# A change to a kernel

A Trainium2 kernel in Tile. Each change is traced through the code before it is run; then its result is given, and at the end why.

## The inputs

From the reference program:

~~~python
kernel_name = 'mk_conv_attn_hybrid_d4_conv_nhwc96_4543e3'
~~~

The reference program's inputs, by name, type and shape:

~~~text
x: float32 [4, 64, 64, 96]
L0_conv_in_proj_w: float32 [384, 96]
L0_conv_conv_w: float32 [192, 1, 3, 3]
L0_conv_conv_b: float32 [192]
L0_conv_x_proj_w: float32 [4, 38, 192]
L0_conv_dt_w: float32 [4, 192, 6]
L0_conv_dt_b: float32 [4, 192]
L0_conv_A_logs: float32 [768, 16]
L0_conv_Ds: float32 [768]
L0_conv_ln_w: float32 [192]
L0_conv_ln_b: float32 [192]
L0_conv_out_proj_w: float32 [96, 192]
L1_conv_in_proj_w: float32 [384, 96]
L1_conv_conv_w: float32 [192, 1, 3, 3]
L1_conv_conv_b: float32 [192]
L1_conv_x_proj_weight: float32 [4, 38, 192]
L1_conv_dt_projs_weight: float32 [4, 192, 6]
L1_conv_dt_projs_bias: float32 [4, 192]
L1_conv_A_logs: float32 [768, 16]
L1_conv_Ds: float32 [768]
L1_conv_ln_gamma: float32 [192]
L1_conv_ln_beta: float32 [192]
L1_conv_out_proj_w: float32 [96, 192]
L2_attn_Wqkv: float32 [96, 288]
L2_attn_bqkv: float32 [288]
L2_attn_Wff: float32 [96, 96]
L2_attn_bff: float32 [96]
L2_ffn_W1: float32 [384, 96]
L2_ffn_b1: float32 [384]
L2_ffn_W2: float32 [96, 384]
L2_ffn_b2: float32 [96]
L3_attn_Wqkv: float32 [96, 288]
L3_attn_bqkv: float32 [288]
L3_attn_Wff: float32 [96, 96]
L3_attn_bff: float32 [96]
L3_ffn_W1: float32 [384, 96]
L3_ffn_b1: float32 [384]
L3_ffn_W2: float32 [96, 384]
L3_ffn_b2: float32 [96]
~~~

## The kernel

This version passes the check below. Parts that the changes do not touch are left out, as marked.

~~~python
from contextlib import ExitStack
import concourse.bass as bass
import concourse.tile as tile
from concourse import mybir
from concourse.masks import make_identity
from concourse._compat import with_exitstack
F32 = mybir.dt.float32
F16 = mybir.dt.float16
BF16 = mybir.dt.bfloat16
F8 = mybir.dt.float8e5
AF = mybir.ActivationFunctionType
ALU = mybir.AluOpType
C = 96
D = 192
N = 16
R = 6
K = 4
HW = 64
L = HW * HW
T = 512
NT = L // T
TB = 1024
NTB = L // TB
J = 3
NG = 2
GN = N // NG
MANUAL = {mybir.EngineType.PE, mybir.EngineType.DVE, mybir.EngineType.Activation, mybir.EngineType.Pool}
POOL_N = (1, 4, 7, 10, 13)
@with_exitstack
def kernel_body(ctx: ExitStack, tc: tile.TileContext, ins, out, layers=(0, 1, 2, 3)):
    nc = tc.nc
    NB = out.shape[0]
    wp = ctx.enter_context(tc.tile_pool(name="wp", bufs=1))
    sp = ctx.enter_context(tc.tile_pool(name="sp", bufs=1))
    ps = ctx.enter_context(tc.tile_pool(name="ps", bufs=1, space=bass.MemoryType.PSUM))
    dr = ctx.enter_context(tc.tile_pool(name="dr", bufs=1, space=bass.MemoryType.DRAM))
    def st(shape, dtype, tag, bufs, name=None):
        return sp.tile(shape, dtype, tag=tag, name=name or tag, bufs=bufs)
    def psB():
        return ps.tile([128, TB], F32, tag="psB", name="psB", bufs=2)
    def psY():
        return ps.tile([128, TB], F32, tag="psY", name="psY", bufs=1)
    def psM(shape):
        return ps.tile(shape, F32, tag="psM", name="psM", bufs=2)
    def rep(shape, name):
        return st(shape, F32, "rep", 11, name)
    def flow(shape, name, dtype=F32):
        return st(shape, dtype, "flow", 6, name)
    def part(shape, name):
        return st(shape, F32, "part", 4, name)
    def wide(shape, name):
        return st(shape, F32, "wide", 4, name)
    def thin(shape, name):
        return st(shape, F32, "thin", 3, name)
    def small(shape, name, dtype=F32):
        return st(shape, dtype, name, 2, name)
    ident = wp.tile([128, 128], F32, tag="ident", name="ident")
    make_identity(nc, ident)
    mhalf = wp.tile([128, 32], F32, tag="mhalf", name="mhalf")
    nc.vector.memset(mhalf, -0.5)
    gmat = wp.tile([C, C], F32, tag="gmat", name="gmat")
    nc.sync.dma_start(gmat, ins["c_gmat"])
    hmask = wp.tile([C, C], F32, tag="hmask", name="hmask")
# ... lines 64 to 68 left out
    sel = wp.tile([96, N, 128], BF16, tag="sel", name="sel")
# ... lines 70 to 75 left out
    fold = wp.tile([128, 64], F32, tag="fold", name="fold")
    nc.vector.tensor_add(fold, ident[:, 0:64], ident[:, 64:128])
    def per_channel(name, cols, src, tag):
        t = wp.tile([128, J, cols], F32, tag=tag, name=tag)
        for i in range(2):
            nc.sync.dma_start(t[64 * i : 64 * i + 64], src.rearrange("(j c) k -> c j k", c=64))
        return t
    def scan_weights(li):
        p = f"L{li}_"
        a = wp.tile([128, K, J, N // 2], F32, tag=p + "a", name=p + "a")
# ... lines 86 to 93 left out
        nc.vector.tensor_scalar_mul(a, a, -1.0)
        return {"a": a, "dtb": per_channel("dtb", K, ins[p + "dtb"], p + "dtb")}
    W = {li: scan_weights(li) for li in layers if li < 2}
    def conv_weights(li):
        p = f"L{li}_"
        w = {"cb": per_channel("cb", 1, ins[p + "cb"], p + "cb")}
        wf = w["wf"] = st([C, 9, D], F32, "wf", 1)
        nc.sync.dma_start(wf, ins[p + "cw"].partition_broadcast(C))
        wx = thin([C, D], "wx")
        nc.sync.dma_start(wx, ins[p + "win"][:, 0:D])
        nc.vector.tensor_mul(wf, wf, wx.unsqueeze(1).broadcast_to([C, 9, D]))
        wz = w["wz"] = st([C, D], F32, "wz", 1)
        nc.sync.dma_start(wz, ins[p + "win"][:, D:])
        return w
    def tail_weights(li):
        p = f"L{li}_"
        lnw, lnb, ds = (per_channel(n, m, ins[p + n], p + n) for n, m in (("lnw", 1), ("lnb", 1), ("ds", K)))
        ow = st([128, J, C], F32, "w1", 1, "ow")
        dsum = small([128, J, 1], "dsum")
        dg = st([128, J, 128], F32, "dg", 1)
        for i in range(2):
            nc.sync.dma_start(ow[64 * i : 64 * i + 64], ins[p + "ow"].rearrange("(j c) o -> c j o", c=64))
        nc.vector.reduce_sum(dsum, ds, axis=mybir.AxisListType.X)
        for j in range(J):
            nc.vector.tensor_scalar_mul(dg[:, j, :], ident, dsum[:, j, :])
        return {"ow": ow, "lnw": lnw, "lnb": lnb, "dg": dg}
    def mlp_weights():
        at = [li for li in layers if li >= 2]
        n = len(at)
        ff = st([C + 1, n, C], F32, "w1", 1, "ff")
        w1 = st([C, n, 4 * C], F8, "wz", 1, "w1q")
        w2 = st([128, n, 3, C], F8, "dg", 1, "w2q")
        b1f = small([128, n, 3], "b1f")
        b2f = st([128, n, C], F32, "dtw", 1, "b2f")
        def quantized(q, src, shape):
            t = wide(shape, "wq")
            nc.sync.dma_start(t, src)
            nc.vector.tensor_copy(q, t, saturate=False)
        qkv = st([C + 1, n, 3 * C], F32, "wf", 1, "qkv")
        for a, li in enumerate(at):
            p = f"L{li}_"
            for t, name in ((qkv, "qkv"), (ff, "ff")):
                nc.sync.dma_start(t[0:C, a], ins[p + "w" + name])
                nc.sync.dma_start(t[C : C + 1, a], ins[p + "b" + name])
            quantized(w1[:, a], ins[p + "w1"], [C, 4 * C])
            quantized(w2[:, a], ins[p + "w2"].rearrange("(m p) c -> p m c", p=128), [128, 3, C])
            b1 = small([128, 3], "b1q", F8)
            quantized(b1, ins[p + "b1"], [128, 3])
            nc.vector.tensor_copy(b1f[:, a], b1)
            b2 = small([128, C], "b2q", F8)
            quantized(b2, ins[p + "b2"].partition_broadcast(128), [128, C])
            nc.vector.tensor_copy(b2f[:, a], b2)
        return {li: {"qkv": qkv[:, a], "ff": ff[:, a], "w1": w1[:, a], "w2": w2[:, a], "b1f": b1f[:, a], "b2f": b2f[:, a]}
                for a, li in enumerate(at)}
    def rsqrt(var, n, m, eps):
        t = small([n, m], f"rs{m}")
        nc.vector.tensor_scalar_add(t, var, eps)
        r = small([n, m], f"rstd{m}")
        nc.gpsimd.tensor_tensor(r, t, mhalf[0:n, 0:m], ALU.pow)
        return r
    MORE = 2
    eps = wp.tile([128, 1], F32, tag="eps", name="eps")
    nc.vector.memset(eps, 1e-5)
    def conv_pieces(w, xin, xc, zg, done):
        norms = []
        for i in range(2):
            stats = small([C, NT, 6], "gst")
            for t in range(NT):
                xb = thin([C, T], "xb")
                nc.sync.dma_start(xb, xin[i][:, t * T : (t + 1) * T])
                if t:
                    yield False
                nc.vector.bn_stats(stats[:, t, :], xb)
            mv = small([C, 2], "gmv")
            nc.vector.bn_aggr(mv, stats)
            yield False
            pm = psM([C, 1])
            nc.tensor.matmul(pm, gmat, mv[:, 0:1], start=True, stop=True)
            yield True
            mean = small([C, 1], "gmean")
            nc.vector.tensor_copy(mean, pm)
            dev = small([C, 1], "gdev")
            nc.vector.tensor_sub(dev, mv[:, 0:1], mean)
            nc.vector.tensor_mul(dev, dev, dev)
            nc.vector.tensor_add(dev, dev, mv[:, 1:2])
            yield False
            pv = psM([C, 1])
            nc.tensor.matmul(pv, gmat, dev, start=True, stop=True)
            yield True
            t = small([C, 1], "grs")
# ... lines 184 to 208 left out
        for t in range(NT):
            pads, coming = coming, None
            yield False
            for i in range(2):
                nc.scalar.activation(pads[i][1], pads[i][1], AF.Identity, bias=norms[i][1], scale=norms[i][0])
            yield False
            for j in range(J):
                px = psM([128, T])
                for tap in range(9):
                    for i in range(2):
                        nc.tensor.matmul(
                            px[64 * i : 64 * i + 64], w["wf"][:, tap, 64 * j : 64 * j + 64],
                            pads[i][0][:, tap // 3 : tap // 3 + rows, tap % 3 : tap % 3 + HW],
                            start=(tap == 0), stop=(tap == 8),
                        )
                    yield MORE if tap < 8 else True
                xo = thin([128, T], "xo")
                nc.scalar.activation(xo, px, AF.Silu, bias=w["cb"][:, j, :])
                pz = psM([128, T])
                for i in range(2):
                    nc.tensor.matmul(
                        pz[64 * i : 64 * i + 64], w["wz"][:, 64 * j : 64 * j + 64],
                        pads[i][0][:, 1 : 1 + rows, 1 : 1 + HW], start=True, stop=True,
                    )
                zo = thin([128, T], "zo")
                nc.scalar.activation(zo, pz, AF.Silu)
                nc.sync.dma_start(xc[:, j, t * T : (t + 1) * T], xo)
                nc.sync.dma_start(zg[:, j, t * T : (t + 1) * T], zo)
                if j == J - 1 and t + 1 < NT:
                    coming = load(t + 1)
                if j == J - 1:
                    done[0] += 1
                yield False
    def tail_pieces(w, y, xc, zg, xin, xout, wide=wide, thin=thin, psM=psM):
        U = 256
        for t in range(L // U):
            tt = slice(t * U, (t + 1) * U)
            yu, xu, yt, zu = (wide([128, J, U], n) for n in ("yu", "xu", "yt", "zu"))
            yt = yt.rearrange("p j (q c) -> p (j q c)", q=2).rearrange("p (q i j c) -> p q i j c", q=2, i=2, j=J)
            yn = yu.rearrange("p j c -> p (j c)").rearrange("p (q j i c) -> p q j i c", q=2, j=J, i=2)
            nc.sync.dma_start(yu, y[:, :, tt])
            nc.sync.dma_start(xu, xc[:, :, tt])
            nc.sync.dma_start(zu, zg[:, :, tt])
            yield False
            yield False
            stats = small([128, 2, 2, 6], "yst")
            def statistics(q):
                for i in range(2):
                    nc.vector.bn_stats(stats[:, q, i, :], yt[:, q, i].rearrange("p j c -> p (j c)"))
            for q in range(2):
                tok = slice(q * 128, (q + 1) * 128)
                pt = psM([128, 2, D])
                for j in range(J):
                    o = pt[:, :, 64 * j : 64 * j + 64]
                    nc.tensor.matmul(o, yu[:, j, tok], ident, start=True, stop=False)
                    nc.tensor.matmul(o, xu[:, j, tok], w["dg"][:, j, :], start=False, stop=True)
                yield True
                nc.scalar.copy(yt[:, q], pt.rearrange("p i (j c) -> p i j c", j=J))
                if q:
                    statistics(0)
            yield False
            statistics(1)
            mv = small([128, 4, 2], "ymv")
# ... lines 272 to 284 left out
            def normalize(q):
                for i in range(2):
                    c = 2 * q + i
                    nc.scalar.activation(
                        yn[:, q, :, i, :], yt[:, q, i], AF.Identity, bias=nb[:, c : c + 1], scale=rstd[:, c : c + 1]
                    )
            normalize(0)
            for q in range(2):
                tok = slice(q * 128, (q + 1) * 128)
                at = slice(t * U + q * 128, t * U + (q + 1) * 128)
                xr = thin([C, 2, 128], "xr")
                for i in range(2):
                    nc.sync.dma_start(xr[:, i, :], xin[i][:, at])
                yield False
                pn = psM([128, J, 128])
                for j in range(J):
                    nc.tensor.transpose(pn[:, j, :], yn[:, q, j].rearrange("p i c -> p (i c)"), ident)
                yield True
                for j in range(J):
                    nc.scalar.activation(
                        pn[:, j, :], pn[:, j, :], AF.Identity, bias=w["lnb"][:, j, :], scale=w["lnw"][:, j, :]
                    )
                yield True
                yield True
                gt = thin([128, J, 128], "gt")
                nc.vector.tensor_mul(gt, pn, zu[:, :, tok])
                if q == 0:
                    normalize(1)
                yield True
                xo = thin([C, 2, 128], "xn")
                for i in range(2):
                    half = slice(64 * i, 64 * i + 64)
                    po = psM([C, 128])
                    nc.tensor.matmul(po, ident[0:C, 0:C], xr[:, i, :], start=True, stop=False)
                    for j in range(J):
                        nc.tensor.matmul(po, w["ow"][half, j, :], gt[half, j, :], start=False, stop=(j == J - 1))
                    yield True
                    nc.scalar.copy(xo[:, i, :], po)
                    nc.sync.dma_start(xout[i][:, at], xo[:, i, :])
            yield False
    def pieces(li, k, t):
        if li == 0:
            if k in (0, 2):
                tt = t if k == 0 else NTB - 1 - t
                img = lambda v: v[:, tt * TB : (tt + 1) * TB]
                view = lambda v: v if k == 0 else v[:, ::-1]
                return img, [(view, lambda o: o)], lambda py, v: [
                    (py[:, s * T : (s + 1) * T], view(v)[:, s * T : (s + 1) * T]) for s in range(2)
                ]
            cols = TB // HW
            tt = t if k == 1 else NTB - 1 - t
            img = lambda v: v.rearrange("p (h w) -> p h w", w=HW)[:, :, tt * cols : (tt + 1) * cols]
            def view(v):
                v = v.rearrange("p h w -> p w h")
                return v if k == 1 else v[:, ::-1, ::-1]
            return img, [(view, lambda o: o.rearrange("p (w h) -> p w h", h=HW))], lambda py, v: [
                (py[:, s * T : (s + 1) * T], view(v)[:, s * cols // 2 : (s + 1) * cols // 2]) for s in range(2)
            ]
        img = lambda v: v[:, t * TB : (t + 1) * TB]
        if k == 0:
            return img, [(lambda v: v, lambda o: o)], None
        s = 1 << k
        n = TB // (s * HW)
        def by_row(r):
            return (
                lambda v: v.rearrange("p (a i b j) -> p i a b j", i=s, j=s, b=HW // s)[:, r],
                lambda o: o.rearrange("p (a b i j) -> p i a b j", i=s, j=s, b=HW // s)[:, r],
            )
        def by_band(a):
            return (
                lambda v: v.rearrange("p (a i b j) -> p a b i j", i=s, j=s, b=HW // s)[:, a],
                lambda o: o.rearrange("p (a b i j) -> p a b i j", i=s, j=s, b=HW // s)[:, a],
            )
        def resumed(py, v):
            v = v.rearrange("p (a i b j) -> p a b i j", i=s, j=s, b=HW // s)
            return [(py[:, a * TB // n : (a + 1) * TB // n], v[:, a]) for a in range(n)]
        return img, [by_row(r) for r in range(s)] if s < n else [by_band(a) for a in range(n)], resumed
    def imaged(li, k, v):
        return v.rearrange("p (h w) -> p h w", h=HW) if li == 0 and k in (1, 3) else v
    def prepare(ph, k, t):
        li = phases[ph][0]
        img, views, resumed = pieces(li, k, t)
        p = {"views": views, "img": img, "resumed": resumed, "dus": [None] * J, "deltas": [None] * J}
        xs, deltas = [], []
        halves = [slice(s * T, (s + 1) * T) for s in range(2)]
        raws, pps, cuts, rests, pds = [], [], [], [], []
        held = {}
        def weights():
            if t == 0:
                xp = st([128, J, 76], F32, "xp", 1)
                nc.sync.dma_start(xp, ins[f"L{li}_xp"][k])
                dtw = st([76, J, 128], F32, "dtw", 1)
                nc.sync.dma_start(dtw[64:76], ins[f"L{li}_dtw"][k])
                order[0] = (xp, dtw)
        def load(j):
            if k == 0:
                xs.append(st([128, TB], F32, "xs", 3))
                nc.sync.dma_start(xs[j], img(xcd[ph][:, j, :]))
                return
            r = imaged(li, k, st([128, TB], F32, "delta", 3, "xraw"))
            nc.sync.dma_start(r, img(xcd[ph][:, j, :]))
            raws.append(r)
        def permute(j):
            xs.append(st([128, TB], F32, "xs", 3))
            for src, dst in views:
                nc.scalar.copy(dst(xs[j]), src(raws[j]))
        def project(s, j):
            if j == 0:
                pps.append(psM([76, T]))
            nc.tensor.matmul(
                pps[s], order[0][0][:, j, :], xs[j][:, halves[s]], start=(j == 0), stop=(j == J - 1)
            )
        def cut0(s):
            if s == 0:
                p["parts"] = st([96, TB], BF16, "spB", 2)
                p["bc"] = dr.tile([4 * N, TB], F32, tag="bc", name="bc", bufs=2)
            cuts.append(st([2 * N, 3, T], BF16, "cut", 1))
            rests.append(thin([76, T], "proj"))
            nc.scalar.copy(rests[s], pps[s])
            nc.scalar.copy(cuts[s][:, 0, :], pps[s][0 : 2 * N])
            nc.sync.dma_start(p["bc"][:, halves[s]], rests[s][0 : 4 * N])
        def cut1(s):
            held["rest"] = st([2 * N, T], F32, "rest", 1)
            nc.vector.tensor_sub(held["rest"], pps[s][0 : 2 * N], cuts[s][:, 0, :])
        def cut2(s):
            nc.scalar.copy(cuts[s][:, 1, :], held["rest"])
        def cut3(s):
            nc.gpsimd.tensor_sub(cuts[s][:, 2, :], held["rest"], cuts[s][:, 1, :])
            for q in range(3):
                nc.sync.dma_start(p["parts"][32 * q : 32 * q + 32, halves[s]], cuts[s][:, q, :])
        def steps(s, j):
            pds.append(psM([128, T]))
            nc.tensor.matmul(
                pds[-1], order[0][1][64:76, j, :], rests[s][64:76], start=True, stop=True
            )
        def biased(s, j):
            if s == 0:
                deltas.append(st([128, TB], F32, "delta", 3))
            nc.scalar.activation(
                deltas[j][:, halves[s]], pds[J * s + j], AF.Identity, bias=W[li]["dtb"][:, j, k : k + 1]
            )
        def softplus():
            for j in range(J):
                nc.scalar.activation(deltas[j], deltas[j], AF.Softplus)
        def inputs(j):
            nc.gpsimd.tensor_mul(xs[j], deltas[j], xs[j])
        def twice(j):
            for key, of in (("deltas", deltas), ("dus", xs)):
                p[key][j] = [st([128, TB], F32, "dup", 12, key[:-1]) for _ in range(2)]
                for i in range(2):
                    for h in range(2):
                        nc.sync.dma_start(p[key][j][i][64 * h : 64 * h + 64], of[j][64 * i : 64 * i + 64])
        plan = {}
        def at(place, what, *arg):
            plan.setdefault(place, []).append((what, *arg))
# ... lines 440 to 458 left out
    def rows_of(at, g):
        first = (at * NG + g) * J * GN
        out = []
        for n in range(g * GN, (g + 1) * GN):
            for v in (0, 1):
                if v or n in POOL_N:
                    out.append((first + n - g * GN - (7 if v else 9), at, v, n))
        return sorted(out)
    def spread(task):
        _, at, v, n = task
        r = reps[at, v, n] = rep([128, TB], "crep" if v else "brep")
        row = 2 * N * v + N * (n % 2) + n - n % 2
        for h in range(2):
            nc.sync.dma_start(r[64 * h : 64 * h + 64], made[at]["bc"][row + h].partition_broadcast(64))
    def begin(i):
        at, g, j, n = tiles[i]
        f = flow([128, TB + 1], "f")
        pb = psB()
        if n in POOL_N:
            nc.gpsimd.tensor_mul(f[:, 1:], made[at]["dus"][j][n % 2], reps[at, 0, n])
        else:
            decays(i, f[:, 1:])
        scanned[i] = (pb, f)
    def row(i):
        at, g, j, n = tiles[i]
        if n not in POOL_N:
            for s in range(2):
                ss = slice(s * T, (s + 1) * T)
                nc.tensor.matmul(
                    scanned[i][0][:, ss], sel[:, n, :], made[at]["parts"][:, ss], start=True, stop=True
                )
    def decays(i, out):
        at, g, j, n = tiles[i]
        ph, k, t = blocks[at]
        nc.scalar.activation(
            out, made[at]["deltas"][j][n % 2], AF.Exp, scale=W[phases[ph][0]]["a"][:, k, j, n // 2 : n // 2 + 1]
        )
    def product(i):
        at, g, j, n = tiles[i]
        if n not in POOL_N:
            nc.vector.tensor_mul(scanned[i][0], scanned[i][0], made[at]["dus"][j][n % 2])
    def scan(i):
        at, g, j, n = tiles[i]
# ... lines 502 to 512 left out
    def weigh(i):
        at, g, j, n = tiles[i]
        f = scanned[i][1]
        nc.gpsimd.tensor_mul(f[:, 0:TB], f[:, 1:], reps[at, 1, n])
    def recall(i):
        at, g, j, n = tiles[i]
        ph, k, t = blocks[at]
        if k:
            sums[at, j] = imaged(phases[ph][0], k, part([128, TB], "yold"))
            nc.sync.dma_start(sums[at, j], made[at]["img"](yd[ph][:, j, :]))
    def resume(i):
        at, g, j, n = tiles[i]
        py = sums[at, g, j] = psY()
# ... lines 526 to 530 left out
        else:
            parts = [(py[:, s * T : (s + 1) * T], old[:, s * T : (s + 1) * T]) for s in range(2)]
        banks = len(parts) * T // TB
        for m, (o, v) in enumerate(parts):
            nc.tensor.matmul(o, ident, v, start=(m % banks == 0), stop=False)
    def gather(i):
        at, g, j, n = tiles[i]
        py = sums[at, g, j]
        two = [scanned.pop(e)[1] for e in (i - 1, i)]
        fresh = g == 0 and blocks[at][1] == 0 and n == 1
        for s in range(2):
            ss = slice(s * T, (s + 1) * T)
            for e in range(2):
                nc.tensor.matmul(
                    py[64 * e : 64 * e + 64, ss], fold, two[e][:, ss],
                    start=fresh, stop=(n == g * GN + GN - 1),
                )
    def flush(i):
        at, g, j, n = tiles[i]
        ph, k, t = blocks[at]
        py = sums.pop((at, g, j))
        if g < NG - 1:
            sums[at, j] = part([128, TB], "ysum")
            nc.scalar.copy(sums[at, j], py)
            return
        yb = imaged(phases[ph][0], k, part([128, TB], "ynew"))
        for src, dst in made[at]["views"]:
            nc.scalar.copy(src(yb), dst(py))
        nc.sync.dma_start(made[at]["img"](yd[ph][:, j, :]), yb)
    def token_norm(xt):
        mv = small([128, 32, 2], "tmv")
        for q in range(32):
            ts = small([128, 6], "tst")
            nc.vector.bn_stats(ts, xt[q // 8][:, q % 8, :])
            nc.vector.bn_aggr(mv[:, q, :], ts)
        return mv, rsqrt(mv[:, :, 1], 128, 32, 1e-5)
    def normed_block(xt, t, mv, rstd):
        pn = psB()[0:C, 0:T]
        for q in range(4):
            a = 4 * t + q
            tn = thin([128, C], "tn")
            nc.vector.tensor_scalar(
                tn, xt[t // 2][:, a % 8, :], mv[:, a, 0:1], rstd[:, a : a + 1], ALU.subtract, ALU.mult
            )
            nc.tensor.transpose(pn[:, q * 128 : (q + 1) * 128], tn, ident)
        return pn
    def attention(li, xt):
        w = W[li]
        mv, rstd = token_norm(xt)
        tnT = [st([C + 1, TB], F32, "dup", 12, "tnT") for _ in range(NTB)]
        for tn in tnT:
            nc.gpsimd.memset(tn[C : C + 1, :], 1.0)
        pkv = psY()[0:C, 0:C]
        for t in range(NT):
            pn = normed_block(xt, t, mv, rstd)
            tn = tnT[t // 2][:, t % 2 * T : t % 2 * T + T]
            nc.scalar.copy(tn[0:C], pn)
            for q in range(4):
                a = 4 * t + q
                pk = psM([128, 2 * C])
                nc.tensor.matmul(pk, tn[:, q * 128 : (q + 1) * 128], w["qkv"][:, C:], start=True, stop=True)
                kv = flow([128, 2 * C], "kv")
                nc.scalar.copy(kv, pk)
                nc.tensor.matmul(pkv, kv[:, 0:C], kv[:, C:], start=(a == 0), stop=(a == 31))
        kvm = thin([C, C], "kvm")
        nc.vector.tensor_mul(kvm, pkv, hmask)
        for t in range(NT):
            pq = psB()[0:C, 0:T]
            nc.tensor.matmul(pq, w["qkv"][:, 0:C], tnT[t // 2][:, t % 2 * T : t % 2 * T + T], start=True, stop=True)
            qT = flow([C, T], "qT")
            nc.scalar.copy(qT, pq)
            pv = psM([C, T])
            nc.tensor.matmul(pv, kvm, qT, start=True, stop=True)
            yT = flow([C + 1, T], "yT")
            nc.gpsimd.memset(yT[C : C + 1, :], 1.0)
            nc.scalar.copy(yT[0:C, :], pv)
            po = psM([128, 4, 128])
            for q in range(4):
                nc.tensor.matmul(po[:, q, 0:C], yT[:, q * 128 : (q + 1) * 128], w["ff"], start=True, stop=True)
            xb = xt[t // 2][:, t % 2 * 4 : t % 2 * 4 + 4, :]
            nc.vector.tensor_add(xb, po[:, :, 0:C], xb)
    def feed_forward(li, xt):
        w = W[li]
        mv, rstd = token_norm(xt)
        for t in range(NT):
            pn = normed_block(xt, t, mv, rstd)
            tq = st([C, T], F8, "delta", 3, "tq")
            nc.vector.tensor_copy(tq, pn, saturate=False)
            hq = st([128, 3, T], F8, "delta", 3, "hq")
            for m in range(3):
                ph = psM([128, T])
                nc.tensor.matmul(ph, w["w1"][:, m * 128 : (m + 1) * 128], tq, start=True, stop=True)
                h16 = flow([128, T], "h16", F16)
                nc.scalar.copy(h16, ph)
                r16 = flow([128, T], "r16", F16)
                nc.vector.tensor_scalar(r16, h16, w["b1f"][:, m : m + 1], 0.0, ALU.add, ALU.max)
                nc.vector.tensor_copy(hq[:, m, :], r16, saturate=False)
            po = psY()[:, 0:T].rearrange("p (q c) -> p q c", c=128)
            for q in range(4):
                for m in range(3):
                    nc.tensor.matmul(
                        po[:, q, 0:C], hq[:, m, q * 128 : (q + 1) * 128], w["w2"][:, m, :],
                        start=(m == 0), stop=(m == 2),
                    )
            o16 = st([128, 4, C], F16, "xs", 3, "o16")
            nc.scalar.copy(o16, po[:, :, 0:C])
            ob = st([128, 4, C], F16, "xs", 3, "ob")
            nc.vector.tensor_add(ob, o16, w["b2f"].unsqueeze(1).broadcast_to([128, 4, C]))
            xb = xt[t // 2][:, t % 2 * 4 : t % 2 * 4 + 4, :]
            nc.vector.tensor_add(xb, ob, xb)
    pairs = NB // 2
    phases = [(li, pair) for li in (0, 1) if li in layers for pair in range(pairs)]
    xcd, zgd, yd = (
        [dr.tile([128, J, L], F32, tag=f"{n}{ph}", name=f"{n}{ph}") for ph in range(len(phases))]
        for n in ("xcd", "zgd", "yd")
    )
    xd = {(li, b): dr.tile([C, L], F32, tag=f"xd{li}{b}", name=f"xd{li}{b}") for li in (0, 1) for b in range(NB)}
    xof = {b: ins["x"][b] for b in range(NB)}
    xins = []
    for li, pair in phases:
        two = (2 * pair, 2 * pair + 1)
        xins.append([xof[b] for b in two])
        xof.update({b: xd[li, b] for b in two})
    done = [[0] for _ in phases]
    cw, tw = {}, {}
    def conv(ph):
        li = phases[ph][0]
        if li not in cw:
            cw[li] = conv_weights(li)
        yield from conv_pieces(cw[li], xins[ph], xcd[ph], zgd[ph], done[ph])
    def tail(ph, **slots):
        li, pair = phases[ph]
        if li not in tw:
            tw[li] = tail_weights(li)
        yield from tail_pieces(
            tw[li], yd[ph], xcd[ph], zgd[ph], xins[ph], [xd[li, 2 * pair + i] for i in range(2)], **slots
        )
    def behind(ph):
        if ph == 0:
            yield from convs[0]
        if ph + 1 < len(phases) and ph == 0:
            yield from conv(1)
        if ph > 0:
            yield from tail(ph - 1)
            if ph + 1 < len(phases):
                yield from conv(ph + 1)
    blocks = [(ph, k, t) for ph in range(len(phases)) for k in range(K) for t in range(NTB)]
    tiles = [(at, g, j, n) for at in range(len(blocks)) for g in range(NG) for j in range(J)
             for n in range(g * GN, (g + 1) * GN)]
    per = NG * J * GN
    made, reps, sums, states, scanned, order = {}, {}, {}, {}, {}, [None]
    end = len(tiles)
    with tc.manual_schedule(engines=MANUAL):
        convs = [conv(0)]
        while done[0][0] < TB // T:
            next(convs[0])
        made[0], plan, kept = prepare(*blocks[0])
        for place in sorted(plan):
            for what, *arg in plan[place]:
                what(*arg)
        aside, holds = None, False
        def advance():
            nonlocal aside, holds
            holds = next(aside, None) if aside is not None else None
            if holds is None:
                aside = None
        rows = [row for at in range(len(blocks)) for g in range(NG) for row in rows_of(at, g)]
        for i in range(-9, end + 4):
# ... lines 699 to 719 left out
            if 0 <= i < end:
# ... lines 721 to 725 left out
                if at + 1 < len(blocks):
# ... lines 727 to 730 left out
                    if place == min(plan):
                        need = (t1 + 1) * TB // T if k1 == 0 else NT
                        while done[ph1][0] < need:
                            advance()
                    if place == kept[0]:
                        while holds:
                            advance()
                for what, *arg in plan.get(place, ()):
                    what(*arg)
                if aside is not None and not (plan and place in kept):
                    advance()
                    if holds == MORE and (i % 2 == 0 or done[0][0] < NT):
                        advance()
            if 0 <= i - 2 < end and tiles[i - 2][3] % GN == 0:
                resume(i - 2)
        while aside is not None:
            advance()
    count = [0]
    def bank(shape):
        count[0] += 1
        if count[0] % 2:
            return psM(shape)
        b = psB()[0 : shape[0], 0:T]
        if len(shape) == 2:
            return b[:, 0 : shape[1]]
        return b[:, 0 : shape[1] * shape[2]].rearrange("p (a b) -> p a b", b=shape[2])
    for _ in tail(len(phases) - 1, wide=rep, thin=flow, psM=bank):
        pass
    W.update(mlp_weights())
    for b in range(NB):
        xt = [st([128, 8, C], F32, "dup", 12, "xt") for _ in range(NTB)]
        for t in range(NT):
            xb = rep([C, T], "xb")
            nc.sync.dma_start(xb, xof[b][:, t * T : (t + 1) * T])
            pt = psM([128, 4, 128])
            for q in range(4):
                nc.tensor.transpose(pt[:, q, 0:C], xb[:, q * 128 : (q + 1) * 128], ident[0:C, 0:C])
            nc.scalar.copy(xt[t // 2][:, t % 2 * 4 : t % 2 * 4 + 4, :], pt[:, :, 0:C])
        for li in (2, 3):
            if li in layers:
                attention(li, xt)
                feed_forward(li, xt)
        for t in range(NTB):
            nc.sync.dma_start(out[b, t * TB : (t + 1) * TB].rearrange("(a p) c -> p a c", p=128), xt[t])
def lay_out(inputs):
    import numpy as np
    a = {}
    x = np.asarray(inputs["x"])
    a["x"] = x.transpose(0, 3, 1, 2).reshape(x.shape[0], C, L)
    names = {
        0: ("x_proj_w", "dt_w", "dt_b", "ln_w", "ln_b"),
        1: ("x_proj_weight", "dt_projs_weight", "dt_projs_bias", "ln_gamma", "ln_beta"),
    }
    for li, (xp, dtw, dtb, lnw, lnb) in names.items():
        g = {k: np.asarray(inputs[f"L{li}_conv_{k}"]) for k in
             ("in_proj_w", "conv_w", "conv_b", xp, dtw, dtb, "A_logs", "Ds", lnw, lnb, "out_proj_w")}
        p = f"L{li}_"
        a[p + "win"] = g["in_proj_w"].T
        a[p + "cw"] = g["conv_w"].reshape(D, 9).T
        a[p + "cb"] = g["conv_b"].reshape(D, 1)
        px, pd = g[xp].reshape(K, R + 2 * N, J, 64), g[dtw].reshape(K, J, 64, R)
        both = np.zeros((K, 128, J, 76), np.float32)
        back = np.zeros((K, 12, J, 128), np.float32)
        for i in range(2):
            half = slice(64 * i, 64 * i + 64)
            both[:, half, :, 16 * i : 16 * i + 16] = px[:, R : R + N].transpose(0, 3, 2, 1)
            both[:, half, :, 32 + 16 * i : 48 + 16 * i] = px[:, R + N :].transpose(0, 3, 2, 1)
            both[:, half, :, 64 + R * i : 64 + R * (i + 1)] = px[:, :R].transpose(0, 3, 2, 1)
            back[:, R * i : R * (i + 1), :, half] = pd.transpose(0, 3, 1, 2)
        a[p + "xp"], a[p + "dtw"] = both, back
        a[p + "dtb"] = g[dtb].T
        a[p + "alog"] = g["A_logs"].reshape(K, D, N)
        a[p + "ds"] = g["Ds"].reshape(K, D).T
        a[p + "lnw"] = g[lnw].reshape(D, 1)
        a[p + "lnb"] = g[lnb].reshape(D, 1)
        a[p + "ow"] = g["out_proj_w"].T
    for li in (2, 3):
        p, q = f"L{li}_", f"L{li}_attn_"
        a[p + "wqkv"] = np.asarray(inputs[q + "Wqkv"])
        a[p + "bqkv"] = np.asarray(inputs[q + "bqkv"]).reshape(1, 3 * C)
        a[p + "wff"] = np.asarray(inputs[q + "Wff"])
        a[p + "bff"] = np.asarray(inputs[q + "bff"]).reshape(1, C)
        q = f"L{li}_ffn_"
        a[p + "w1"] = np.asarray(inputs[q + "W1"]).T
        a[p + "b1"] = np.asarray(inputs[q + "b1"]).reshape(3, 128).T
        a[p + "w2"] = np.asarray(inputs[q + "W2"]).T
        a[p + "b2"] = np.asarray(inputs[q + "b2"])
    a["c_gmat"] = np.kron(np.eye(C // 3), np.full((3, 3), 1.0 / 3.0)).astype(np.float32)
    a["c_hmask"] = np.kron(np.eye(C // 16), np.full((16, 16), 0.25)).astype(np.float32)
    return {k: np.ascontiguousarray(v) for k, v in a.items()}
def build(a, layers=(0, 1, 2, 3)):
    import concourse.bacc as bacc
    import numpy as np
    nc = bacc.Bacc("TRN2", target_bir_lowering=False, num_devices=1)
    arrays = {f"in_{k}": v for k, v in a.items()}
    aps = {
        k: nc.dram_tensor(f"in_{k}", v.shape, mybir.dt.from_np(v.dtype), kind="ExternalInput").ap()
        for k, v in a.items()
    }
    out = nc.dram_tensor("out_0", (a["x"].shape[0], L, C), F32, kind="ExternalOutput").ap()
    with tile.TileContext(nc) as tc:
        kernel_body(tc, aps, out, layers=layers)
    return nc, arrays
def kernel(**inputs):
    from concourse.bass_utils import run_bass_kernel_spmd as run
    a = lay_out(inputs)
    nc, arrays = build(a)
    r = run(nc, [arrays], core_ids=[0])
    return r.results[0]["out_0"].reshape(a["x"].shape[0], HW, HW, C)
~~~

## The check

Each version is built for the chip and then run in the instruction-level simulator with its race detector on. The run must end, and the outputs must be finite and agree with the reference within bounds. A version can fail by a data race, a semaphore race, a deadlock, NaN or inf, wrong values, a read of memory that it has not written, or a refusal by the build. The simulator fills memory that was never written with NaN and refuses most reads of bytes that still belong to an earlier tile. Tile gives a tile its slot at its first write; tiles of one tag take their slots in the order in which the code first writes them, while other ready work may be reordered; a deadlock over slots is found when the kernel is built.

## Change 1, to the kernel above

~~~diff
--- before.py
+++ after.py
@@ -120,21 +120,22 @@
     def mlp_weights():
         at = [li for li in layers if li >= 2]
         n = len(at)
-        ff = st([C + 1, n, C], F32, "w1", 1, "ff")
         w1 = st([C, n, 4 * C], F8, "wz", 1, "w1q")
         w2 = st([128, n, 3, C], F8, "dg", 1, "w2q")
         b1f = small([128, n, 3], "b1f")
         b2f = st([128, n, C], F32, "dtw", 1, "b2f")
+        pj = st([C + 1, n, 5 * C + 1], F32, "wf", 1, "pj")
         def quantized(q, src, shape):
             t = wide(shape, "wq")
             nc.sync.dma_start(t, src)
             nc.vector.tensor_copy(q, t, saturate=False)
-        qkv = st([C + 1, n, 3 * C], F32, "wf", 1, "qkv")
         for a, li in enumerate(at):
             p = f"L{li}_"
-            for t, name in ((qkv, "qkv"), (ff, "ff")):
-                nc.sync.dma_start(t[0:C, a], ins[p + "w" + name])
-                nc.sync.dma_start(t[C : C + 1, a], ins[p + "b" + name])
+            nc.sync.dma_start(pj[0:C, a, 0 : 2 * C], ins[p + "wqkv"][:, C:])
+            nc.sync.dma_start(pj[C : C + 1, a, 0 : 2 * C], ins[p + "bqkv"][:, C:])
+            nc.sync.dma_start(pj[:, a, 2 * C : 3 * C + 1], ins[p + "wqt"])
+            nc.sync.dma_start(pj[0:C, a, 3 * C + 1 : 4 * C + 1], ins[p + "wff"])
+            nc.sync.dma_start(pj[C : C + 1, a, 4 * C + 1 :], ins[p + "bff"])
             quantized(w1[:, a], ins[p + "w1"], [C, 4 * C])
             quantized(w2[:, a], ins[p + "w2"].rearrange("(m p) c -> p m c", p=128), [128, 3, C])
             b1 = small([128, 3], "b1q", F8)
@@ -143,14 +144,8 @@
             b2 = small([128, C], "b2q", F8)
             quantized(b2, ins[p + "b2"].partition_broadcast(128), [128, C])
             nc.vector.tensor_copy(b2f[:, a], b2)
-        return {li: {"qkv": qkv[:, a], "ff": ff[:, a], "w1": w1[:, a], "w2": w2[:, a], "b1f": b1f[:, a], "b2f": b2f[:, a]}
+        return {li: {"pj": pj[:, a], "w1": w1[:, a], "w2": w2[:, a], "b1f": b1f[:, a], "b2f": b2f[:, a]}
                 for a, li in enumerate(at)}
-    def rsqrt(var, n, m, eps):
-        t = small([n, m], f"rs{m}")
-        nc.vector.tensor_scalar_add(t, var, eps)
-        r = small([n, m], f"rstd{m}")
-        nc.gpsimd.tensor_tensor(r, t, mhalf[0:n, 0:m], ALU.pow)
-        return r
     MORE = 2
     eps = wp.tile([128, 1], F32, tag="eps", name="eps")
     nc.vector.memset(eps, 1e-5)
@@ -239,7 +234,7 @@
                 if j == J - 1:
                     done[0] += 1
                 yield False
-    def tail_pieces(w, y, xc, zg, xin, xout, wide=wide, thin=thin, psM=psM):
+    def tail_pieces(w, y, xc, zg, xin, xout, tokens, wide=wide, thin=thin, psM=psM):
         U = 256
         for t in range(L // U):
             tt = slice(t * U, (t + 1) * U)
@@ -311,6 +306,21 @@
                 if q == 0:
                     normalize(1)
                 yield True
+                if tokens:
+                    xo = thin([128, 2, C], "xn")
+                    po = psM([128, 2, C])
+                    for i in range(2):
+                        half = slice(64 * i, 64 * i + 64)
+                        nc.tensor.matmul(po[:, i, :], xr[:, i, :], ident[0:C, 0:C], start=True, stop=False)
+                        for j in range(J):
+                            nc.tensor.matmul(
+                                po[:, i, :], gt[half, j, :], w["ow"][half, j, :], start=False, stop=(j == J - 1)
+                            )
+                        yield True
+                    nc.scalar.copy(xo, po)
+                    for i in range(2):
+                        nc.sync.dma_start(xout[i][at], xo[:, i, :])
+                    continue
                 xo = thin([C, 2, 128], "xn")
                 for i in range(2):
                     half = slice(64 * i, 64 * i + 64)
@@ -557,94 +567,128 @@
         for src, dst in made[at]["views"]:
             nc.scalar.copy(src(yb), dst(py))
         nc.sync.dma_start(made[at]["img"](yd[ph][:, j, :]), yb)
-    def token_norm(xt):
-        mv = small([128, 32, 2], "tmv")
-        for q in range(32):
-            ts = small([128, 6], "tst")
-            nc.vector.bn_stats(ts, xt[q // 8][:, q % 8, :])
-            nc.vector.bn_aggr(mv[:, q, :], ts)
-        return mv, rsqrt(mv[:, :, 1], 128, 32, 1e-5)
-    def normed_block(xt, t, mv, rstd):
-        pn = psB()[0:C, 0:T]
-        for q in range(4):
-            a = 4 * t + q
-            tn = thin([128, C], "tn")
-            nc.vector.tensor_scalar(
-                tn, xt[t // 2][:, a % 8, :], mv[:, a, 0:1], rstd[:, a : a + 1], ALU.subtract, ALU.mult
+    Q = TB // 128
+    def normed(xt):
+        ts = small([128, Q, 2, 3], "tst")
+        for q in range(Q):
+            nc.vector.bn_stats(ts[:, q].rearrange("p h s -> p (h s)"), xt[:, q, :])
+        dif, tot, dev, rs, rstd, nb = (small([128, Q], n) for n in ("tdif", "ttot", "tdev", "trs", "trstd", "tnb"))
+        nc.vector.tensor_sub(dif, ts[:, :, 0, 1], ts[:, :, 1, 1])
+        nc.vector.tensor_add(tot, ts[:, :, 0, 1], ts[:, :, 1, 1])
+        nc.vector.tensor_add(dev, ts[:, :, 0, 2], ts[:, :, 1, 2])
+        nc.vector.scalar_tensor_tensor(dif, dif, C / 4, dif, ALU.mult, ALU.mult)
+        nc.vector.tensor_add(dev, dev, dif)
+        nc.vector.tensor_scalar(rs, dev, 1.0 / C, 1e-5, ALU.mult, ALU.add)
+        nc.gpsimd.tensor_tensor(rstd, rs, mhalf[:, 0:Q], ALU.pow)
+        nc.vector.scalar_tensor_tensor(nb, tot, -0.5, rstd, ALU.mult, ALU.mult)
+        tn = flow([128, Q, C + 1], "tn")
+        nc.gpsimd.memset(tn[:, :, C : C + 1], 1.0)
+        pn = psB()[0 : C + 1]
+        for q in range(Q):
+            nc.scalar.activation(
+                tn[:, q, 0:C], xt[:, q, :], AF.Identity, bias=nb[:, q : q + 1], scale=rstd[:, q : q + 1]
             )
-            nc.tensor.transpose(pn[:, q * 128 : (q + 1) * 128], tn, ident)
-        return pn
-    def attention(li, xt):
-        w = W[li]
-        mv, rstd = token_norm(xt)
-        tnT = [st([C + 1, TB], F32, "dup", 12, "tnT") for _ in range(NTB)]
-        for tn in tnT:
-            nc.gpsimd.memset(tn[C : C + 1, :], 1.0)
-        pkv = psY()[0:C, 0:C]
-        for t in range(NT):
-            pn = normed_block(xt, t, mv, rstd)
-            tn = tnT[t // 2][:, t % 2 * T : t % 2 * T + T]
-            nc.scalar.copy(tn[0:C], pn)
-            for q in range(4):
-                a = 4 * t + q
-                pk = psM([128, 2 * C])
-                nc.tensor.matmul(pk, tn[:, q * 128 : (q + 1) * 128], w["qkv"][:, C:], start=True, stop=True)
-                kv = flow([128, 2 * C], "kv")
-                nc.scalar.copy(kv, pk)
-                nc.tensor.matmul(pkv, kv[:, 0:C], kv[:, C:], start=(a == 0), stop=(a == 31))
-        kvm = thin([C, C], "kvm")
-        nc.vector.tensor_mul(kvm, pkv, hmask)
-        for t in range(NT):
-            pq = psB()[0:C, 0:T]
-            nc.tensor.matmul(pq, w["qkv"][:, 0:C], tnT[t // 2][:, t % 2 * T : t % 2 * T + T], start=True, stop=True)
-            qT = flow([C, T], "qT")
-            nc.scalar.copy(qT, pq)
-            pv = psM([C, T])
-            nc.tensor.matmul(pv, kvm, qT, start=True, stop=True)
-            yT = flow([C + 1, T], "yT")
-            nc.gpsimd.memset(yT[C : C + 1, :], 1.0)
-            nc.scalar.copy(yT[0:C, :], pv)
+            nc.tensor.transpose(pn[:, q * 128 : (q + 1) * 128], tn[:, q, :], ident)
+        return tn, pn
+    def gram(xt, pg, first, end):
+        tn, pn = normed(xt)
+        tT = rep([C + 1, TB], "tT")
+        nc.scalar.copy(tT, pn)
+        for q in range(Q):
+            nc.tensor.matmul(
+                pg, tn[:, q, :], tn[:, q, :], start=(first and q == 0), stop=(end and q == Q - 1)
+            )
+        return tT
+    def attention(w, pg):
+        pj = w["pj"]
+        wk, wv, wq, wo = (pj[:, c * C : (c + 1) * C] for c in (0, 1, 2, 3))
+        wq, wo, out = pj[:, 2 * C : 3 * C + 1], pj[0:C, 3 * C + 1 : 4 * C + 1], pj[:, 4 * C + 1 :]
+        def product(shape, lhsT, rhs):
+            p = psM(shape)
+            nc.tensor.matmul(p, lhsT, rhs, start=True, stop=True)
+            return p
+        def kept(p, shape):
+            t = st(shape, F32, "xs", 3, "gm")
+            nc.scalar.copy(t, p)
+            return t
+        g = kept(pg, [C + 1, C + 1])
+        gk = kept(product([C + 1, C], g, wk), [C + 1, C])
+        pvk = product([C, C], wv, gk)
+        vk = st([C, C], F32, "xs", 3, "gm")
+        nc.vector.tensor_mul(vk, pvk, hmask)
+        nc.scalar.copy(out[0:C], product([C, C], vk, wo))
+        m = small([C + 1, C], "mm")
+        nc.scalar.copy(m, product([C + 1, C], wq, out))
+        return m
+    def attended(xt, tT, m):
+        for h in range(2):
             po = psM([128, 4, 128])
             for q in range(4):
-                nc.tensor.matmul(po[:, q, 0:C], yT[:, q * 128 : (q + 1) * 128], w["ff"], start=True, stop=True)
-            xb = xt[t // 2][:, t % 2 * 4 : t % 2 * 4 + 4, :]
+                a = 4 * h + q
+                nc.tensor.matmul(po[:, q, 0:C], tT[:, a * 128 : (a + 1) * 128], m, start=True, stop=True)
+            xb = xt[:, 4 * h : 4 * h + 4, :]
             nc.vector.tensor_add(xb, po[:, :, 0:C], xb)
-    def feed_forward(li, xt):
-        w = W[li]
-        mv, rstd = token_norm(xt)
-        for t in range(NT):
-            pn = normed_block(xt, t, mv, rstd)
-            tq = st([C, T], F8, "delta", 3, "tq")
-            nc.vector.tensor_copy(tq, pn, saturate=False)
+    def feed_forward(w, xt, po):
+        _, pn = normed(xt)
+        tq = st([C, TB], F8, "delta", 3, "tq")
+        nc.vector.tensor_copy(tq, pn[0:C], saturate=False)
+        for h in range(2):
             hq = st([128, 3, T], F8, "delta", 3, "hq")
             for m in range(3):
                 ph = psM([128, T])
-                nc.tensor.matmul(ph, w["w1"][:, m * 128 : (m + 1) * 128], tq, start=True, stop=True)
-                h16 = flow([128, T], "h16", F16)
+                nc.tensor.matmul(
+                    ph, w["w1"][:, m * 128 : (m + 1) * 128], tq[:, h * T : (h + 1) * T], start=True, stop=True
+                )
+                h16 = st([128, T], F16, "wide", 4, "h16")
                 nc.scalar.copy(h16, ph)
-                r16 = flow([128, T], "r16", F16)
+                r16 = st([128, T], F16, "spB", 2, "r16")
                 nc.vector.tensor_scalar(r16, h16, w["b1f"][:, m : m + 1], 0.0, ALU.add, ALU.max)
                 nc.vector.tensor_copy(hq[:, m, :], r16, saturate=False)
-            po = psY()[:, 0:T].rearrange("p (q c) -> p q c", c=128)
             for q in range(4):
                 for m in range(3):
                     nc.tensor.matmul(
                         po[:, q, 0:C], hq[:, m, q * 128 : (q + 1) * 128], w["w2"][:, m, :],
                         start=(m == 0), stop=(m == 2),
                     )
-            o16 = st([128, 4, C], F16, "xs", 3, "o16")
+            o16 = st([128, 4, C], F16, "thin", 3, "o16")
             nc.scalar.copy(o16, po[:, :, 0:C])
-            ob = st([128, 4, C], F16, "xs", 3, "ob")
-            nc.vector.tensor_add(ob, o16, w["b2f"].unsqueeze(1).broadcast_to([128, 4, C]))
-            xb = xt[t // 2][:, t % 2 * 4 : t % 2 * 4 + 4, :]
-            nc.vector.tensor_add(xb, ob, xb)
+            nc.gpsimd.tensor_add(o16, o16, w["b2f"].unsqueeze(1).broadcast_to([128, 4, C]))
+            xb = xt[:, 4 * h : 4 * h + 4, :]
+            nc.vector.tensor_add(xb, o16, xb)
+            yield
+    def behind_scans(b, pg, po):
+        xt = [st([128, Q, C], F32, *(("dup", 12) if b < 3 else ("part", 4)), "xt") for _ in range(NTB)]
+        for t in range(NTB):
+            nc.sync.dma_start(xt[t], xtd[b][t * TB : (t + 1) * TB].rearrange("(a p) c -> p a c", p=128))
+        at = [li for li in layers if li >= 2]
+        tT = [None] * NTB
+        for t in range(NTB if at else 0):
+            tT[t] = gram(xt[t], pg, t == 0, t == NTB - 1)
+            yield
+        for li, following in zip(at, at[1:] + [None]):
+            m = attention(W[li], pg)
+            yield
+            for t in range(NTB):
+                attended(xt[t], tT[t], m)
+                yield
+                yield from feed_forward(W[li], xt[t], po)
+                if following:
+                    tT[t] = gram(xt[t], pg, t == 0, t == NTB - 1)
+                    yield
+                else:
+                    nc.sync.dma_start(out[b, t * TB : (t + 1) * TB].rearrange("(a p) c -> p a c", p=128), xt[t])
+        if not at:
+            for t in range(NTB):
+                nc.sync.dma_start(out[b, t * TB : (t + 1) * TB].rearrange("(a p) c -> p a c", p=128), xt[t])
     pairs = NB // 2
+    last = max(li for li in layers if li < 2)
     phases = [(li, pair) for li in (0, 1) if li in layers for pair in range(pairs)]
     xcd, zgd, yd = (
         [dr.tile([128, J, L], F32, tag=f"{n}{ph}", name=f"{n}{ph}") for ph in range(len(phases))]
         for n in ("xcd", "zgd", "yd")
     )
     xd = {(li, b): dr.tile([C, L], F32, tag=f"xd{li}{b}", name=f"xd{li}{b}") for li in (0, 1) for b in range(NB)}
+    xtd = [dr.tile([L, C], F32, tag=f"xtd{b}", name=f"xtd{b}") for b in range(NB)]
     xof = {b: ins["x"][b] for b in range(NB)}
     xins = []
     for li, pair in phases:
@@ -663,7 +707,8 @@
         if li not in tw:
             tw[li] = tail_weights(li)
         yield from tail_pieces(
-            tw[li], yd[ph], xcd[ph], zgd[ph], xins[ph], [xd[li, 2 * pair + i] for i in range(2)], **slots
+            tw[li], yd[ph], xcd[ph], zgd[ph], xins[ph],
+            [xtd[2 * pair + i] if li == last else xd[li, 2 * pair + i] for i in range(2)], li == last, **slots
         )
     def behind(ph):
         if ph == 0:
@@ -757,21 +802,15 @@
     for _ in tail(len(phases) - 1, wide=rep, thin=flow, psM=bank):
         pass
     W.update(mlp_weights())
-    for b in range(NB):
-        xt = [st([128, 8, C], F32, "dup", 12, "xt") for _ in range(NTB)]
-        for t in range(NT):
-            xb = rep([C, T], "xb")
-            nc.sync.dma_start(xb, xof[b][:, t * T : (t + 1) * T])
-            pt = psM([128, 4, 128])
-            for q in range(4):
-                nc.tensor.transpose(pt[:, q, 0:C], xb[:, q * 128 : (q + 1) * 128], ident[0:C, 0:C])
-            nc.scalar.copy(xt[t // 2][:, t % 2 * 4 : t % 2 * 4 + 4, :], pt[:, :, 0:C])
-        for li in (2, 3):
-            if li in layers:
-                attention(li, xt)
-                feed_forward(li, xt)
-        for t in range(NTB):
-            nc.sync.dma_start(out[b, t * TB : (t + 1) * TB].rearrange("(a p) c -> p a c", p=128), xt[t])
+    sums = psY()
+    running = []
+    for step in range(0, 1000):
+        if step % 6 == 0 and step // 6 < NB:
+            b = step // 6
+            running.append(behind_scans(b, sums[0 : C + 1, 0 : C + 1], sums[:, T:].rearrange("p (q c) -> p q c", c=128)))
+        running = [r for r in running if next(r, running) is not running]
+        if not running:
+            break
 def lay_out(inputs):
     import numpy as np
     a = {}
@@ -807,6 +846,10 @@
     for li in (2, 3):
         p, q = f"L{li}_", f"L{li}_attn_"
         a[p + "wqkv"] = np.asarray(inputs[q + "Wqkv"])
+        a[p + "wqt"] = np.zeros((C + 1, C + 1), np.float32)
+        a[p + "wqt"][:C, :C] = a[p + "wqkv"][:, :C].T
+        a[p + "wqt"][:C, C] = np.asarray(inputs[q + "bqkv"])[:C]
+        a[p + "wqt"][C, C] = 1.0
         a[p + "bqkv"] = np.asarray(inputs[q + "bqkv"]).reshape(1, 3 * C)
         a[p + "wff"] = np.asarray(inputs[q + "Wff"])
         a[p + "bff"] = np.asarray(inputs[q + "bff"]).reshape(1, C)
~~~

### Trace

1. The diff, hunk by hunk.
 - `mlp_weights`: `ff` (tag w1) and `qkv` (tag wf) become `pj` [97, n, 481] F32 on tag wf.
 - `rsqrt` is removed.
 - `tail_pieces`: gains `tokens`. The last phase writes token-major rows to `xout[i][at]` through a psM tile [128, 2, 96].
 - `token_norm`, `normed_block` and `attention` become `normed`, `gram`, `attention`, `attended`; `feed_forward` is a generator. Tags: tst and other small ones, flow (6), rep (11), psB (2), psM (2), xs (3), `mm` (small, 2), delta (3), wide, spB, thin.
 - `behind_scans`: one generator per image, `xt` on dup (12) for b < 3, else part (4).
 - `xtd` in DRAM, `last`, and the tail's call.
 - The final loop: one psY tile `sums`, bank 0 as `pg`, bank 1 as `po`; a new image joins every 6 steps.
 - `lay_out`: `wqt` [97, 97].

2. `pj`. Per partition, 2·481·4 = 3848 bytes, below the 9·192·4 = 6912 of the conv tile on tag wf. Columns: 0:192 k and v, 192:289 `wqt`, 289:385 `wff`, 385:481 the out block. Rows 0:96 of 385:481 have no DMA. Does anything read them unwritten? `nc.scalar.copy(out[0:C], product([C, C], vk, wo))` writes them before `product([C + 1, C], wq, out)`; row 96 comes from `bff`. Closed. The names wk, wv use c = 0, 1; wq and wo are rebound on the next line.

3. `rsqrt`. Its one printed caller, `token_norm`, also goes. Lines of `conv_pieces` and `tail_pieces` are left out, so they are not judged.

4. Tail. `xn` [128, 2, 96] takes 768 bytes per partition, less than the [C, 2, 128] tile it replaces. Each i slice takes the residual matmul with start, then three without, and finishes before the other begins. The second start clears bits of the first's bank, but the first is complete by then, and the Trainium skill's PSUM page says data are not cleared. `xtd` rows [128, 96] match `xout[i][at]`. Closed.

5. Normalisation. `bn_stats` yields 6 values, split as two triples; variance over 96 is (M2a + M2b + 24·dif²)/96, and `C / 4` = 24. `nb` = −0.5·tot·rstd. `tn` is 8·97·4 = 3104 bytes, below the flow slot's 1025·4 = 4100. `tn[..., C]` is set to 1.0 before the transposes. `pn` [97, 1024] spans two banks, each transpose within one. The Pool operands are in SBUF. Closed.

6. The number of images. `("dup", 12) if b < 3 else ("part", 4)` with NTB = 4 fits three images in dup and a fourth in part, so the code is laid out for NB = 4. NB is at least 2 because of the pairs.

7. One generator's calls, by local index: 0–3 gram t0..t3; 4 attention; 5 attended t0; 6, 7 feed_forward; 8 gram t0 for the next layer; 9, 10–11, 12 for t1; 13, 14–15, 16 for t2; 17, 18–19, 20 for t3; 21 attention of layer 3; 22, 25, 28, 31 attended of layer 3. Images b0, b1, b2, b3 begin at global steps 0, 6, 12, 18.

8. Do two images share `pg` while it accumulates? Image b1 adds t0..t3 at steps 6, 7, 8, 9. At step 8 image b0 runs first and issues `gram(xt[t], pg, t == 0, ...)` with start. That start overwrites b1's t0 and t1; then b1 adds t2 and t3 onto b0's tile, and `attention` of b1 reads the mixture at step 10. Tile orders these accesses, so no race arises; on a chip the values are wrong. This needs the kernel to run, so the build comes first.

9. `po` in bank 1: each half writes, is copied to `o16`, and the next writer waits on that read. Between `pg` and `po` the banks differ. Closed.

10. Slots of `mm`, 2 of them, each held from `attention` until the last `attended` of that layer. Layer 2: b0 writes at step 4, last read at 17; b1 writes at 10, last read at 6+17 = 23; b2 writes at 16, last read at 12+17 = 29. At step 16 both slots are held. Does b2's write lock up? It needs b0's read at step 17. The last product of b2 holds one psM slot while its copy waits. At step 17 b0 comes first in the list; its two `po` tiles can use the other psM slot one after the other, and their inputs exist. Then b0's m is freed. This one closes.

11. Step 21: b0's layer 3 `m = small([C + 1, C], "mm")`. The slots are held by b1 (last read step 23) and b2 (last read step 29). Can b1's read at step 23 go ahead? It is `attended`, whose `po = psM(...)` is first written by `nc.tensor.matmul(po[:, q, 0:C], tT[...], m, ...)`. Before it in code, at step 22, b0's `attended` t0 of layer 3 makes its own psM tiles, first written by a matmul that reads b0's new m. Tiles of one tag are first written in code order, so b1's `po` cannot be first written before b0's `po`. The cycle: b0's m waits for b1's last read; that read is a first write of psM behind b0's `po`; b0's `po` waits for b0's m. The alternative, b2's slot, is freed only at step 29, further back in the same psM order. No reordering of other ready work breaks it.

12. Tag rep, 11 slots: at step 19 the held `tT` tiles are b0 3, b1 3, b2 3, b3 2 = 11, and at step 20 b0's gram wants a twelfth. Its release could come from b2's `attended` at step 21, which reads an m that exists, and the gram matmuls read `tn` and not `tT`. So this delay alone does not show a cycle.

13. dup: three images of four tiles fill 12 slots. The other new tags are short-lived: `gm` on xs has 3 slots, for g, gk, vk, all consumed within one `attention`. No further cycle is seen there.

14. Weighing. With four images, the cycle over `mm` and psM at steps 21 to 23 stands on every schedule and is found at the build, before any value is computed. On a chip the shared `pg` of step 8 would give wrong finite values for two images or more, and it would be the first failure only if NB were 2. The forecast is a deadlock found when the kernel is built, with wrong values as second choice.

Verdict before the run: it deadlocks (chance of passing: 3 in 100).

### Result

The version deadlocked.

~~~text
DeadlockException: Deadlock detected!
Tile mm_56915 (needed by I-56918, InstTensorCopy from kernel.py::621) is waiting for a slot of tag 'mm' (without tag= or offset=, a tile's tag is its name) of pool 'sp' (bufs=2); all of that tag's slots are held by mm_55397, mm_56182.
Tile tT_56840 (needed by I-56841, InstTensorCopy from kernel.py::596) is waiting for a slot of tag 'rep' of pool 'sp' (bufs=11); all of that tag's slots are held by tT_55176, tT_55292, tT_55493, tT_55871, tT_55923, tT_56025, tT_56077, tT_56372, tT_56514, tT_56654, tT_56706.
Tile psB_56994 (needed by I-56996, InstMatmult from kernel.py::591) is waiting for a slot of tag 'psB' (without tag= or offset=, a tile's tag is its name) of pool 'ps' (bufs=2); all of that tag's slots are held by psB_56823, psB_56875.
Tile tn_57523 (needed by I-57524, InstMemset from kernel.py::585) is waiting for a slot of tag 'flow' of pool 'sp' (bufs=6); all of that tag's slots are held by tn_56992, tn_57056, tn_57108, tn_57207, tn_57389, tn_57471.
If the tiles on a line above must be live at the same time, raise bufs= for their tag or give some of them another tag.
  line 880, in kernel: nc, arrays = build(a)
  line 874, in build: with tile.TileContext(nc) as tc:
~~~

## Trying a fix

Step 11 found it: mm_56915 waits while mm_55397 and mm_56182 hold both mm slots; the full rep line matches step 12. More slots would leave step 8's shared pg. With `step % 6`, images overlap too closely; a stagger of 21 separates both.

~~~diff
--- before.py
+++ after.py
@@ -806,6 +806,6 @@
     running = []
     for step in range(0, 1000):
-        if step % 6 == 0 and step // 6 < NB:
-            b = step // 6
+        if step % 21 == 0 and step // 21 < NB:
+            b = step // 21
             running.append(behind_scans(b, sums[0 : C + 1, 0 : C + 1], sums[:, T:].rearrange("p (q c) -> p q c", c=128)))
         running = [r for r in running if next(r, running) is not running]
~~~

Each image uses pg in local steps 0 to 4 and 8 to 21; at 21 the older image reads it before the next starts. mm is held at 4 to 17 and 21 to 31, so two slots suffice; at most eight tT are live. Four images end by step 97, inside 1000, and overlap remains. Numerical bounds and code never reached before remain the risk. Chance of passing: 83 in 100.

The patched version failed with a data race.

~~~text
PsumBankConflict: PSUM bank conflict (core 0): PE WRITE(psM_40675) and the earlier PE WRITE(psM_40675) both use PSUM bank 1, partitions 0-31, and nothing orders them: the earlier instruction is PE instruction #15259 and engine PE is only synchronized with PE instructions through #15239. PSUM collision: two Tensor Engine matmuls from different row tiles (stationary operands at SBUF partitions 0 and 64, tiling mode 64x128) write the same PSUM bank quadrant (partitions 0-127 and 0-127) without ordering. The PE array runs different row tiles of one tiling mode concurrently; on trn2 this is NRT error 1004 (PSUM_COLLISION) at 4 or more fp32 columns per matmul and silently wrong sums at 1-2 columns. Order the two with a semaphore wait, or put them on different banks. (neuron-cc's scheduler fences such pairs, in a pass concourse does not run; Tile serializes the accesses to each PSUM bank.)
[cut]
~~~

### A second try, on top of the first

The deadlock over mm is gone: the version now builds, and the run shows a second fault that the first had hidden. The message names one tile, psM_40675, written by two matmuls from stationary rows at partitions 0 and 64 in mode 64x128; the rest is cut. In the `tokens` branch, `gt[half, j, :]` has 64 rows and 128 columns, starting at 0 for i = 0 and at 64 for i = 1. Change 1's single `po = psM([128, 2, C])` puts both in one bank, where Tile gives two TensorE writes queue order only, which the Trainium skill's PSUM page does not allow across row tiles. A repair can give each i its own psM tile, as the older branch does. No other printed tile of the change receives both row tiles.

~~~diff
--- before.py
+++ after.py
@@ -309,15 +309,14 @@
                 if tokens:
                     xo = thin([128, 2, C], "xn")
-                    po = psM([128, 2, C])
                     for i in range(2):
                         half = slice(64 * i, 64 * i + 64)
-                        nc.tensor.matmul(po[:, i, :], xr[:, i, :], ident[0:C, 0:C], start=True, stop=False)
+                        po = psM([128, C])
+                        nc.tensor.matmul(po, xr[:, i, :], ident[0:C, 0:C], start=True, stop=False)
                         for j in range(J):
                             nc.tensor.matmul(
-                                po[:, i, :], gt[half, j, :], w["ow"][half, j, :], start=False, stop=(j == J - 1)
+                                po, gt[half, j, :], w["ow"][half, j, :], start=False, stop=(j == J - 1)
                             )
                         yield True
-                    nc.scalar.copy(xo, po)
-                    for i in range(2):
+                        nc.scalar.copy(xo[:, i, :], po)
                         nc.sync.dma_start(xout[i][at], xo[:, i, :])
                     continue
~~~

Two live tiles never share a bank, and a reused psM slot waits for the ScalarE copy, so neither row tile can meet the other's writes unordered. Each `po` lies in one bank and is held across one yield, as in the older branch; `bank` accepts the two-dimensional shape. The remaining risk is in the attention and feed-forward code, whose values the stopped run had not yet compared, above all rounding into F8. Chance of passing: 83 in 100.

The patched version passed the check.

The pass confirms both repairs together: no deadlock, no row-tile race, and outputs within bounds; the patched version was not run on a chip. The patch cures both faults. A stagger of 21 gives up much of the overlap between images that 6 aimed at, though neighbouring images still overlap. No run tested the separation of `pg` alone. The printed code shows no further place to mend.

## Why change 1 failed

The first fault rests on a rule stated under The check: tiles of one tag are first written in code order. Before the change, the final loop finished one image before the next, and no `mm` tile existed.

The second fault rests on the Trainium skill's PSUM page: different row tiles may not write one PSUM bank at the same time, and software has to order them. Before the change, `po = psM([C, 128])` stood inside the loop over i, so each half had its own tile.

The trace in hindsight. The forecast was right, and step 11 decided it. Recounting found one slip that does not touch the forecast: step 1 says that the last phase writes token-major rows, but `li == last` holds for every phase of the last scanned layer, which is two phases with four images. Step 12 follows only the twelfth `tT`; the same step 20 asks for two more.

Step 4 closed the tail too early. It weighed the start flags and the cleared bits, but not the start partitions of `gt[half, j, :]`, 0 and 64, whose products went into one psM bank. The race showed once the program was built. Step 14 is wrong to make step 8's mixing of `pg` the first failure if NB were 2: the tail with the shared `po` comes before the final loop for any NB, so the row-tile race would have stopped that run first.

Four images was inferred in step 6, and the held slots fit it. Step 8's mixing of `pg` was not seen in any run. In the patched version it cannot arise: image 1 first starts `pg` at step 21, after image 0 has read it in the same step. Step 3 left omitted lines unjudged.

To carry over. When interleaved generators keep a tile of a small tag across many yields, list each tile's write step and last-read step. Then check whether the read that frees a slot lies behind, in another tag's first-write order, work that needs the new tile. When two PSUM tiles are merged into one, compare the start partitions of the stationary operands that write it.
